# A change to a kernel

A Trainium2 kernel in raw Bass. Each change is traced through the code before it is run; then its result is given, and at the end why.

## The inputs

The reference program's inputs, by name, type and shape:

~~~text
x: float32 [64, 32, 128]
ctx_1024: float32 [64, 257, 128]
L0_xattn_wq: float32 [128, 1024]
L0_xattn_wk: float32 [128, 1024]
L0_xattn_wv: float32 [128, 1024]
L0_xattn_wo: float32 [1024, 128]
L0_xattn_bo: float32 [128]
L0_xattn_w1: float32 [128, 512]
L0_xattn_b1: float32 [512]
L0_xattn_w2: float32 [512, 128]
L0_xattn_b2: float32 [128]
L0_xattn_ln1_g: float32 [128]
L0_xattn_ln1_b: float32 [128]
L0_xattn_ln2_g: float32 [128]
L0_xattn_ln2_b: float32 [128]
L0_attn_Wq: float32 [8, 16, 128, 64]
L0_attn_bq: float32 [8, 16, 64]
L0_attn_Wk: float32 [8, 16, 128, 64]
L0_attn_bk: float32 [8, 16, 64]
L0_attn_Wv: float32 [8, 16, 128, 64]
L0_attn_bv: float32 [8, 16, 64]
L0_attn_Wo: float32 [8, 1024, 128]
L0_attn_bo: float32 [8, 128]
L0_attn_ln1_s: float32 [8, 128]
L0_attn_ln1_b: float32 [8, 128]
L0_attn_W1: float32 [8, 128, 512]
L0_attn_b1: float32 [8, 512]
L0_attn_W2: float32 [8, 512, 128]
L0_attn_b2: float32 [8, 128]
L0_attn_ln2_s: float32 [8, 128]
L0_attn_ln2_b: float32 [8, 128]
L0_ffn_w_gate: float32 [512, 128]
L0_ffn_w_up: float32 [512, 128]
L0_ffn_w_down: float32 [128, 512]
L1_xattn_Wq: float32 [128, 128]
L1_xattn_Wk: float32 [128, 128]
L1_xattn_Wv: float32 [128, 128]
L1_xattn_Wp: float32 [128, 128]
L1_xattn_focusing_factor: float32 []
L1_attn_Wq: float32 [128, 128]
L1_attn_Wk: float32 [128, 128]
L1_attn_Wv: float32 [128, 128]
L1_ffn_router_w: float32 [128, 8]
L1_ffn_gate_proj: float32 [8, 128, 352]
L1_ffn_up_proj: float32 [8, 128, 352]
L1_ffn_down_proj: float32 [8, 352, 128]
~~~

## The kernel

This version passes the check below. Parts that the changes do not touch are left out, as marked.

~~~python
from contextlib import ExitStack, contextmanager
import numpy as np
import concourse.bass as bass
from concourse import mybir
P = 128
B, S, D = 64, 32, 128
TOK = B * S
HALF = TOK // 2
BANK = 512
F32 = mybir.dt.float32
BF16 = mybir.dt.bfloat16
F32R = mybir.dt.float32r
ACT = mybir.ActivationFunctionType
ALU = mybir.AluOpType
AX_X = mybir.AxisListType.X
LAYERS = 8
HK = 16 * 64
# ... lines 18 to 25 left out
LOG_EXP = "natural_log_exp_and_others"
# ... lines 27 to 29 left out
    def sem(name):
        held.append(nc.alloc_semaphore(prefix + name))
        return held[-1]
# ... lines 33 to 35 left out
def wait_past(eng, sem, value):
    if isinstance(value, int) and value <= 0:
        return
    eng.wait_ge(sem, value)
# ... lines 40 to 43 left out
class Chain:
    def __init__(self, eng, sem, base=0):
        self.eng, self.sem, self.base, self.n = eng, sem, base, 0
    def done(self, ins):
        ins.then_inc(self.sem, 1)
        self.n += 1
        self.eng.wait_ge(self.sem, self.base + self.n)
def bcast(ap, n):
    return ap.unsqueeze(2).broadcast_to([ap.shape[0], ap.shape[1], n])
def by_batch(ap):
    return ap.rearrange("p (b s) -> p b s", s=S)
def layernorm_all(nc, sems, ones, eps, src, dst, psum, tmp, loads=None):
    mean_ready, centred, squared, var_ready, rstd_ready, chain, done = sems
    parts = TOK // BANK
    def of(p):
        return slice(p * BANK, (p + 1) * BANK)
# ... lines 60 to 65 left out
        def _(sp):
            if loads:
                loads(sp)
        @block.tensor
        def _(pe):
            def mean(p):
                nc.tensor.matmul(mean_of(p), ones[:, :], src[:, of(p)], start=True, stop=True).then_inc(mean_ready, 1)
            def var(p):
                pe.wait_ge(squared, p + 1)
                nc.tensor.matmul(var_of(p), ones[:, :], tmp[:, of(p)], start=True, stop=True).then_inc(var_ready, 1)
# ... lines 76 to 90 left out
        def _(pool):
            for p in range(parts):
                pool.wait_ge(centred, p + 1)
                nc.gpsimd.tensor_tensor(tmp[:, of(p)], dst[:, of(p)], dst[:, of(p)], ALU.mult).then_inc(squared, 1)
# ... lines 95 to 104 left out
def l0_attention(nc, x_in, consts, layers_dram):
    with ExitStack() as ctx:
        def sb(name, shape, dt=F32):
            return ctx.enter_context(nc.sbuf_tensor("a_" + name, shape, dt))
        sem = ctx.enter_context(semaphores(nc, "a_"))
        ones, eps5, eps6 = consts["mean"], consts["eps5"], consts["eps6"]
        tile_q, tile_k, tile_v, tile_t = (ctx.enter_context(nc.psum_tensor(f"a_ps{i}", [P, HALF], F32))
# ... lines 112 to 127 left out
        w_loaded = [sem("w_loaded0"), sem("w_loaded1")]
# ... lines 129 to 131 left out
        ln_sems = [sem(n) for n in ("ln_mean", "ln_centred", "ln_squared", "ln_var", "ln_rstd", "ln_chain", "ln_normed")]
# ... lines 133 to 144 left out
        rstd, normed, affine = sem("rstd"), sem("normed"), sem("affine")
# ... lines 146 to 152 left out
        def bank(ap, j):
            return ap[:, j * BANK:(j + 1) * BANK]
# ... lines 155 to 167 left out
            def _(sp):
                with sp.Fori(0, (LAYERS - 2) // 2) as pair:
                    for par in range(2):
                        wait_ahead(sp, affine, 8 * pair + 4 * par + 4)
                        sp.dma_start(w[:, par, :], layers_dram[bass.ds(2 * pair + (par + 2), 1)].rearrange("a p c -> (a p) c")).then_inc(w_loaded[par], 16)
# ... lines 173 to 193 left out
                def mean(k):
                    pe.wait_ge(z_added, k + 1)
                    for j in range(2):
                        last = nc.tensor.matmul(bank(tile_t, j), ones[:, :], bank(z, j), start=True, stop=True)
                    last.then_inc(mean_done, 1)
                def var(k):
                    pe.wait_ge(z_squared, k + 1)
                    for j in range(2):
                        last = nc.tensor.matmul(bank(tile_t, j), ones[:, :], bank(g, j), start=True, stop=True)
                    last.then_inc(var_done, 1)
# ... lines 204 to 503 left out
                def add_residual(k, resid, z_read, part=slice(0, HALF)):
                    dve.wait_ge(gelu_done, k + 1)
                    wait_ahead(dve, affine, z_read)
                    nc.vector.scalar_tensor_tensor(out=z[:, part], in0=g[:, part], scalar=1.0, in1=resid,
                                                   op0=ALU.mult, op1=ALU.add).then_inc(z_added, 1)
                def centre(k, part=slice(0, HALF)):
                    dve.wait_ge(mean_done, k + 1)
                    nc.vector.tensor_tensor(z[:, part], z[:, part], tile_t[:, part], ALU.subtract).then_inc(z_centred, 1)
# ... lines 512 to 643 left out
TILES = TOK // P
# ... lines 645 to 647 left out
        def sb(name, shape, dt=F32):
            return ctx.enter_context(nc.sbuf_tensor("f_" + name, shape, dt))
        sem = ctx.enter_context(semaphores(nc, "f_"))
        ones, ident, eps5 = consts["mean"], consts["ident"], consts["eps5"]
        banks = [ctx.enter_context(nc.psum_tensor(f"f_ps{i}", [P, HALF], F32)) for i in range(4)]
        xn = sb("xn", [P, TOK])
        tmp = sb("tmp", [P, TOK])
        ln_sems = [sem(n) for n in ("ln_mean", "ln_centred", "ln_squared", "ln_var", "ln_rstd", "ln_chain", "ln_normed")]
        wf = sb("wf", [P, 3, FF])
        w_loaded = sem("w_loaded")
# ... lines 658 to 669 left out
        scale = sb("scale", [P, TILES])
# ... lines 671 to 679 left out
        chain, wsum_done, wsum_read = sem("chain"), sem("wsum_done"), sem("wsum_read")
# ... lines 681 to 697 left out
            def _(act):
                act.wait_ge(xq_turned, 1)
                turned = banks[3][:, :].bitcast(BF16).rearrange("p (t c) -> p t c", c=P)
                nc.scalar.activation(xqt[:, :, :], turned, ACT.Copy).then_inc(xq_kept, 1)
# ... lines 702 to 826 left out
EXPERTS = 8
# ... lines 828 to 838 left out
def l1_moe(nc, x_in, consts, dram):
    with ExitStack() as ctx:
        def sb(name, shape, dt=F32):
            return ctx.enter_context(nc.sbuf_tensor("m_" + name, shape, dt))
        sem = ctx.enter_context(semaphores(nc, "m_"))
        ones, ident, eps5 = consts["mean"], consts["ident"], consts["eps5"]
# ... lines 845 to 847 left out
        scratch = nc.dram_tensor("m_scratch", (EXPERTS, TOK), F32, kind="Internal").ap()
        xn = sb("xn", [P, TOK])
        tmp = sb("tmp", [P, TOK])
# ... lines 851 to 858 left out
        ln_sems = [sem(n) for n in ("ln_mean", "ln_centred", "ln_squared", "ln_var", "ln_rstd", "ln_chain", "ln_normed")]
        layernorm_all(nc, ln_sems, ones, eps5, x_in, xn, banks, tmp, first_loads)
        prob = sb("prob", [P, TILES, EXPERTS])
        rank = sb("rank", [P, TILES, EXPERTS])
        beats = sb("beats", [P, TILES, EXPERTS])
        red = sb("red", [P, TILES])
# ... lines 865 to 872 left out
        scores, chain, shifted, exped = (sem(n) for n in ("scores", "chain", "shifted", "exped"))
# ... lines 874 to 879 left out
        def bank(ap, j):
            return ap[:, j * BANK:(j + 1) * BANK]
# ... lines 882 to 884 left out
        with nc.Block() as block:
# ... lines 886 to 973 left out
            def _(act):
# ... lines 975 to 992 left out
                def keep(i):
                    act.wait_ge(w_turned, i + 1)
                    nc.scalar.activation(wt[:, i * HALF:(i + 1) * HALF], tile_o[0:EXPERTS, :], ACT.Copy).then_inc(w_kept, 1)
# ... lines 996 to 999 left out
                act.wait_ge(shifted, 1)
                nc.scalar.activation(prob[:, :, :], prob[:, :, :], ACT.Exp).then_inc(exped, 1)
# ... lines 1002 to 1015 left out
            def _(pool):
                for n in range(3 * UNITS):
# ... lines 1018 to 1020 left out
                    nc.gpsimd.tensor_tensor(hid_lo[0:fn, k % 2, c, :], hid[0:fn, k % 2, c, :], hid_hi[0:fn, k % 2, c, :],
                                            ALU.subtract).then_inc(hid_lo_done, 1)
            @block.vector
            def _(dve):
                steps = Chain(dve, chain)
                def split_tokens(p):
                    dve.wait_ge(xn_hi_done, p + 1)
                    nc.vector.tensor_tensor(bank(xn_lo, p), bank(xn, p), bank(xn_hi, p), ALU.subtract).then_inc(xn_lo_done, 1)
                def split_weights(e):
                    par = e % 2
                    dve.wait_ge(w_hi_done, e + 1)
                    nc.vector.tensor_tensor(w_lo[:, par, :], w[:, par, :], w_hi[:, par, :], ALU.subtract).then_inc(w_lo_done, 1)
                def shift_scores():
                    sc = tile_o[:, 0:TILES * EXPERTS].rearrange("p (t e) -> p t e", e=EXPERTS)
                    dve.wait_ge(scores, 1)
                    steps.done(nc.vector.tensor_reduce(red[:, :], sc, AX_X, ALU.max))
                    nc.vector.tensor_tensor(prob[:, :, :], sc, bcast(red[:, :], EXPERTS), ALU.subtract).then_inc(shifted, 1)
# ... lines 1038 to 1044 left out
                def rank_by(s):
# ... lines 1046 to 1048 left out
                    steps.done(nc.vector.tensor_tensor(rank[:, :, 0:EXPERTS - s], rank[:, :, 0:EXPERTS - s], beats[:, :, 0:EXPERTS - s],
                                                       ALU.subtract))
                def choose():
                    steps.done(nc.vector.scalar_tensor_tensor(out=prob[:, :, :], in0=rank[:, :, :], scalar=2.0, in1=prob[:, :, :],
# ... lines 1053 to 1059 left out
                def output(k):
                    half = k % 2
                    t = slice(half * HALF, (half + 1) * HALF)
# ... lines 1063 to 1067 left out
                    nc.vector.tensor_tensor(x_in[:, t], x_in[:, t], share[:, :], ALU.add).then_inc(added, 1)
# ... lines 1069 to 1075 left out
                dve.wait_ge(exped, 1)
                steps.done(normalise())
# ... lines 1078 to 1096 left out
                    if k % 2 == 0 and k // 2 + 1 < EXPERTS:
                        split_weights(k // 2 + 1)
                output(UNITS - 1)
def pack_moe(a):
    down = np.zeros((EXPERTS, 3 * P, D), np.float32)
    down[:, :EF] = a["L1_ffn_down_proj"]
    down = down.reshape(EXPERTS, 3, P, D).transpose(0, 2, 1, 3).reshape(EXPERTS, P, 3 * D)
    return {"router": a["L1_ffn_router_w"], "experts": np.ascontiguousarray(np.concatenate(
        [a["L1_ffn_gate_proj"], a["L1_ffn_up_proj"], down], axis=2))}
HEADS = 16
DH = D // HEADS
# ... lines 1108 to 1335 stand in the diff
XDH = 64
XC = XH * XDH // P
CTX = 257
MLP = 512
NORM2_MIN = 1e-24
NORM_SCALE = 2.0 ** 16
CT = 2
X_WQ, X_WVT, X_WO, X_WK, X_FIRST = 0, 1024, 2048, 3072, 4096
X_WKT = 0
X_G, X_B = 1024, 1152
# ... lines 1346 to 1355 left out
Y_SLOTS = ((0, 1), (2, 0), (1, 2))
def q_phase(nc, sem, x_in, consts, dram, w, w_loaded, vec, q_res, qn, wvo, wk_hi, wk_lo):
    with ExitStack() as inner:
        def sbi(name, shape, dt=F32):
            return inner.enter_context(nc.sbuf_tensor("x_" + name, shape, dt))
        ones, ident, eps5, back8 = consts["mean"], consts["ident"], consts["eps5"], consts["ln256"]
        banks = [inner.enter_context(nc.psum_tensor(f"x_pa{i}", [P, HALF], F32)) for i in range(4)]
        q_ps, t_ps, m_ps = banks[0:2], banks[2], banks[3]
        own_ps = (banks[0], banks[3])
        tmp = sbi("tmp", [P, TOK])
        xq = sbi("xq", [P, TOK])
        w0 = sbi("w0", [P, X_FIRST])
        sq = sbi("sq", [P, 2, HALF])
        qs = sbi("qs", [P, 2, HALF])
        rq = sbi("rq", [P, 2, XH])
        ctl = sbi("ctl", [B, D])
        lstat, lmv, lrstd = sbi("lstat", [B, 6]), sbi("lmv", [B, 2]), sbi("lrstd", [B, 1])
        kl = sbi("kl", [B, HALF])
        rl = sbi("rl", [B, XH])
        kn_last = sbi("kn_last", [P, B])
        kn_cols = sbi("kn_cols", [P, LGROUPS, 48])
        k_cols = sbi("k_cols", [P, XC, LGROUPS, 2, 16])
        vl = sbi("vl", [P, 2 * LGROUPS, D])
        s_own = sbi("s_own", [P, 2, 2, BANK])
        with nc.Block() as block:
            @block.sync
            def _(sp):
                sp.dma_start(w0[:, :], dram["xattn_w"][:, 0:X_FIRST]).then_inc(w_loaded, 16)
                sp.dma_start(w[:, :], dram["xattn_w"][:, X_FIRST:X_FIRST + X_MLP]).then_inc(w_loaded, 16)
                sp.dma_start(ctl[:, :], dram["ctx"][:, CTX - 1, :]).then_inc(w_loaded, 16)
        for k, (src, dst) in enumerate(((x_in, q_res), (q_res, xq))):
            ln_sems = [sem(f"{n}{k}") for n in ("ln_mean", "ln_centred", "ln_squared", "ln_var", "ln_rstd", "ln_chain", "ln_normed")]
            layernorm_all(nc, ln_sems, ones, eps5, src, dst, banks, tmp)
        tiles = TOK // P
# ... lines 1390 to 1397 left out
        with nc.Block() as block:
            @block.gpsimd
            def _(pool):
                nc.gpsimd.memset(kn_cols[:, :, :], 0.0).then_inc(l_cleared, 1)
                nc.gpsimd.memset(k_cols[:, :, :, :, :], 0.0).then_inc(l_cleared, 1)
# ... lines 1403 to 1488 left out
            def _(act):
                nc.scalar.preload_act_table_set(LOG_EXP)
                def square(t):
# ... lines 1492 to 1499 left out
                def keep(t):
                    act.wait_ge(q_turned, t + 1)
                    nc.scalar.activation(qn[:, :, t * P:(t + 1) * P], t_ps[:, :].rearrange("p (c t) -> p c t", t=P),
                                         ACT.Copy).then_inc(qn_kept, 1)
# ... lines 1504 to 1546 left out
            def _(dve):
# ... lines 1548 to 1554 left out
                def scale(t):
# ... lines 1556 to 1607 left out
def context_loop(nc, sem, consts, dram, w, vec, q_res, qn, wvo, wk_hi, wk_lo):
    with ExitStack() as inner:
        def sbi(name, shape, dt=F32):
            return inner.enter_context(nc.sbuf_tensor("x_" + name, shape, dt))
        def bank_of(name):
            return inner.enter_context(nc.psum_tensor("x_b_" + name, [P, BANK], F32))
        ident, eps5, back8 = consts["ident"], consts["eps5"], consts["ln256"]
# ... lines 1615 to 1620 left out
        stats, mv, rstd = sbi("stats", [P, 2 * CT, 6]), sbi("mv", [P, 2 * CT, 2]), sbi("rstd", [P, 2 * CT])
# ... lines 1622 to 1634 left out
        pairs = B // 2
# ... lines 1636 to 1890 left out
def l0_xattn(nc, x_in, consts, dram):
    with ExitStack() as ctx:
        def sb(name, shape, dt=F32):
            return ctx.enter_context(nc.sbuf_tensor("x_" + name, shape, dt))
        sem = ctx.enter_context(semaphores(nc, "x_"))
        ones, ident, eps5, back8 = consts["mean"], consts["ident"], consts["eps5"], consts["ln256"]
        w = sb("w", [P, X_MLP])
        q_res = sb("q_res", [P, TOK])
        w_loaded = sem("w_loaded")
        def vec(i):
            return w[:, X_VEC + i:X_VEC + i + 1]
        with ExitStack() as attn:
            def sba(name, shape, dt=F32):
                return attn.enter_context(nc.sbuf_tensor("x_" + name, shape, dt))
# ... lines 1905 to 1915 left out
            ln_sems = [sem(f"{n}2") for n in ("ln_mean", "ln_centred", "ln_squared", "ln_var", "ln_rstd", "ln_chain", "ln_normed")]
# ... lines 1917 to 1926 left out
            def of(t):
                return slice(t * BANK, (t + 1) * BANK)
# ... lines 1929 to 1973 left out
    packed = np.concatenate([n("wq"), rows(n("wv").T), rows(n("wo")), n("wk"), rows(n("wk").T),
                             along(n("ln1_g")), along(n("ln1_b")), col(n("bo")), col(n("b1")),
                             col(n("b2")), col(n("ln1_g")), col(n("ln1_b")), col(n("ln2_g")), col(n("ln2_b")),
                             own, n("w1"), rows(n("w2"))], axis=1)
# ... lines 1978 to 1983 left out
UT = 8
FIRST = 3
KV = D + 1
# ... lines 1987 to 1990 left out
        def sb(name, shape, dt=F32):
            return ctx.enter_context(nc.sbuf_tensor("y_" + name, shape, dt))
        sem = ctx.enter_context(semaphores(nc, "y_"))
        ones, ident, eps5, eps6 = consts["mean"], consts["ident"], consts["eps5"], consts["eps6"]
        k_tile0, k_tile1, v_tile, kv = banks = [ctx.enter_context(nc.psum_tensor(f"y_ps{i}", [P, HALF], F32)) for i in range(4)]
        k_tile = (k_tile0, k_tile1)
        xn = sb("xn", [P, TOK])
# ... lines 1998 to 2010 left out
        scale = sb("scale", [P, 2, UT])
        vs = sb("vs", [P, 2, UT, KV])
# ... lines 2013 to 2030 left out
        ln_sems = [sem(n) for n in ("ln_mean", "ln_centred", "ln_squared", "ln_var", "ln_rstd", "ln_chain", "ln_normed")]
# ... lines 2032 to 2034 left out
        def rows_of(n):
            return B if isinstance(n, int) and n == 2 else P
# ... lines 2037 to 2202 left out
            def _(pool):
                pool.wait_ge(scale_set, 3)
                pool.wait_ge(v_kept, 1)
                nc.gpsimd.tensor_tensor(vlm[:, :, :], vl[:, :].unsqueeze(1).broadcast_to([B, B, KV]),
                                        bcast(ident[0:B, 0:B], KV), ALU.mult).then_inc(spread, 1)
# ... lines 2208 to 2323 left out
    ctx = a["ctx_1024"]
    packed = np.concatenate(wt + [same_head / S, same_head / CTX, factor, ctx[:, CTX - 1].T], axis=1).astype(np.float32)
# ... lines 2326 to 2341 left out
    qkv = [a["L0_attn_" + n].transpose(0, 2, 1, 3).reshape(LAYERS, D, HK) for n in ("Wq", "Wk", "Wv")]
# ... lines 2343 to 2356 left out
            def _(sp):
                sp.dma_start(x[:, :], x_in).then_inc(x_loaded, 16)
                sp.dma_start(c[:, :], const_dram).then_inc(x_loaded, 16)
                sp.wait_ge(x_loaded, 32)
# ... lines 2361 to 2369 left out
            def _(sp):
                sp.dma_start(out, x[:, :]).then_inc(x_stored, 16)
                sp.wait_ge(x_stored, 16)
# ... lines 2373 to 2380 left out
        return nc.dram_tensor(name, arrays[name].shape, mybir.dt.from_np(arrays[name].dtype), kind="ExternalInput").ap()
    def packed(d):
        return {k: dram(k, v) for k, v in d.items()}
    x_in = dram("x_t", a["x"].reshape(TOK, D).T)
# ... lines 2385 to 2391 left out
~~~

## The check

Each version is built for the chip and then run in the instruction-level simulator with its race detector on. The run must end, and the outputs must be finite and agree with the reference within bounds. A version can fail by a data race, a semaphore race, a deadlock, NaN or inf, wrong values, a read of memory that it has not written, or a refusal by the build. The simulator fills memory that was never written with NaN and refuses most reads of bytes that still belong to an earlier tile.

## Change 1, to the kernel above

~~~diff
--- before.py
+++ after.py
@@ -1108,228 +1108,351 @@
 GROUPS = 4
 GTOK = TOK // GROUPS
 PAIR_ROWS = 2 * HEADS
-BLOCKS = 4
+BLOCKS = 8
 BPAIRS = GTOK // 2 // BLOCKS
 BCOL = BPAIRS * PAIR_ROWS
+ROW_STEP = 4
+CHUNKS = 4
+CTOK = TOK // CHUNKS
 def l1_attention(nc, x_in, consts, dram):
     with ExitStack() as ctx:
         def sb(name, shape, dt=F32):
             return ctx.enter_context(nc.sbuf_tensor("t_" + name, shape, dt))
         sem = ctx.enter_context(semaphores(nc, "t_"))
         ones, eps5 = consts["mean"], consts["eps5"]
+        ps = ctx.enter_context(nc.psum_tensor("t_ps", [P, 8 * BANK], F32))
+        scratch = [nc.dram_tensor(f"t_scratch{i}", (P, TOK), F32, kind="Internal").ap() for i in range(4)]
         xn = sb("xn", [P, TOK])
         tmp = sb("tmp", [P, TOK])
-        o_t = sb("o_t", [P, TOK])
-        scratch = [nc.dram_tensor(f"t_scratch{i}", (P, TOK), F32, kind="Internal").ap() for i in range(4)]
-        w_loaded = sem("w_loaded")
-        with ExitStack() as inner:
-            def sbi(name, shape, dt=F32):
-                return inner.enter_context(nc.sbuf_tensor("t_" + name, shape, dt))
-            wqkv = sbi("wqkv", [P, 3, P])
-            qkv_t = [tmp, sbi("k_t", [P, TOK]), sbi("v_t", [P, TOK])]
-            by_head = [sbi(n + "8", [P, HEADS, GTOK]) for n in "qkv"]
-            staged = [sbi(n + "s", [P, BCOL]) for n in "qkv"]
-            v_rows = sbi("v_rows", [P, BCOL])
-            prob = sbi("prob", [P, BCOL])
-            prob_t = sbi("prob_t", [P, BCOL])
-            red = sbi("red", [P, BPAIRS])
-            o8 = by_head[0]
-            with ExitStack() as pctx:
-                banks = [pctx.enter_context(nc.psum_tensor(f"t_ps{i}", [P, HALF], F32)) for i in range(4)]
-                ln_sems = [sem(n) for n in ("ln_mean", "ln_centred", "ln_squared", "ln_var", "ln_rstd", "ln_chain", "ln_normed")]
-                layernorm_all(nc, ln_sems, ones, eps5, x_in, xn, banks, tmp,
-                              lambda sp: sp.dma_start(wqkv[:, :, :], dram["attn1"]).then_inc(w_loaded, 16))
-                projected, kept, stored, spread, cleared = (sem(n) for n in ("projected", "kept", "stored", "spread", "cleared"))
-                with nc.Block() as block:
-                    @block.sync
-                    def _(sp):
-                        for i in range(3):
-                            sp.wait_ge(kept, 2 * i + 2)
-                            sp.dma_start(scratch[i], qkv_t[i][:, :]).then_inc(stored, 16)
-                            sp.wait_ge(stored, 16 * (i + 1))
-                            if i == 0:
-                                sp.wait_ge(cleared, 3)
-                            for g in range(GROUPS):
-                                sp.dma_start(by_head[i][32 * g:32 * g + DH, :, :],
-                                             scratch[i].rearrange("(j c) t -> c j t", c=DH)[:, :, g * GTOK:(g + 1) * GTOK]
-                                             ).then_inc(spread, 16)
-                        sp.wait_ge(spread, 16 * 3 * GROUPS)
-                    @block.gpsimd
-                    def _(pool):
-                        for t in by_head:
-                            nc.gpsimd.memset(t[:, :, :], 0.0).then_inc(cleared, 1)
-                    @block.tensor
-                    def _(pe):
-                        pe.wait_ge(w_loaded, 16)
-                        for i in range(3):
-                            for h in range(2):
-                                n = 2 * i + h
-                                if n >= 4:
-                                    pe.wait_ge(kept, n - 3)
-                                for j in range(2):
-                                    last = nc.tensor.matmul(banks[n % 4][:, j * BANK:(j + 1) * BANK], wqkv[:, i, :],
-                                                            xn[:, h * HALF + j * BANK:h * HALF + (j + 1) * BANK],
-                                                            start=True, stop=True)
-                                last.then_inc(projected, 1)
-                    @block.scalar
-                    def _(act):
-                        for n in range(6):
-                            act.wait_ge(projected, n + 1)
-                            nc.scalar.activation(qkv_t[n // 2][:, (n % 2) * HALF:(n % 2 + 1) * HALF], banks[n % 4][:, :],
-                                                 ACT.Copy).then_inc(kept, 1)
-            with ExitStack() as pctx:
-                psum_s = pctx.enter_context(nc.psum_tensor("t_scores", [P, BCOL], F32))
-                psum_o = pctx.enter_context(nc.psum_tensor("t_out", [P, BCOL], F32))
-                (q_staged, k_staged, v_staged, v_turned, scored, maxed, shifted, exped, summed, inverted, scaled,
-                 p_turned, attended) = (sem(n) for n in (
-                    "q_staged", "k_staged", "v_staged", "v_turned", "scored", "maxed", "shifted", "exped", "summed",
-                    "inverted", "scaled", "p_turned", "attended"))
-                s_used, o_free, pe_passed = sem("s_used"), sem("o_free"), sem("pe_passed")
-                gathered, o_stored = sem("gathered"), sem("o_stored")
-                def pairs(ap):
-                    return ap[:, :].rearrange("p (n r) -> p n r", r=PAIR_ROWS)
-                def heads_of(ap, i):
-                    return ap[:, :, bass.ds(i * (2 * BPAIRS), 2 * BPAIRS)].rearrange("p j (n t) -> p n j t", t=2)
-                def rows_of(ap):
-                    return ap[:, :].rearrange("p (n j t) -> p n j t", j=HEADS, t=2)
-                def turns():
-                    for s in range(BPAIRS):
-                        for g in range(GROUPS):
-                            yield g, (s + g * BPAIRS // GROUPS) % BPAIRS
-                with nc.Block() as block:
-                    @block.tensor
-                    def _(pe):
-                        def scores(i, first=False):
-                            pe.wait_ge(q_staged, i + 1)
-                            pe.wait_ge(k_staged, i + 1)
-                            if not first:
-                                pe.wait_ge(shifted, i)
-                            pe.sem_inc(pe_passed, 1)
-                            for g, n in turns():
-                                c = slice(n * PAIR_ROWS, (n + 1) * PAIR_ROWS)
-                                r = slice(32 * g, 32 * g + DH)
-                                last = nc.tensor.matmul(psum_s[32 * g:32 * g + 32, c], staged[0][r, c], staged[1][r, c],
-                                                        start=True, stop=True)
-                            last.then_inc(scored, 1)
-                        def outputs(i):
-                            pe.wait_ge(v_turned, i + 1)
-                            pe.wait_ge(p_turned, i + 1)
-                            pe.wait_ge(o_free, i + 1)
-                            pe.sem_inc(pe_passed, 1)
-                            for g, n in turns():
-                                c = slice(n * PAIR_ROWS, (n + 1) * PAIR_ROWS)
-                                r = slice(32 * g, 32 * g + 32)
-                                last = nc.tensor.matmul(psum_o[r, c], v_rows[r, c], prob_t[r, c], start=True, stop=True)
-                            last.then_inc(attended, 1)
-                        scores(0, True)
-                        with pe.Fori(0, BLOCKS - 1) as i:
-                            scores(i + 1)
-                            outputs(i)
-                        outputs(BLOCKS - 1)
-                    @block.scalar
-                    def _(act):
-                        def exponentials(i):
-                            act.wait_ge(shifted, i + 1)
-                            nc.scalar.activation(prob[:, :], prob[:, :], ACT.Exp).then_inc(exped, 1)
-                        def keep_output(i):
-                            act.wait_ge(attended, i + 1)
-                            nc.scalar.activation(heads_of(o8, i), rows_of(psum_o), ACT.Copy).then_inc(o_free, 1)
-                        act.sem_inc(o_free, 1)
-                        exponentials(0)
-                        with act.Fori(0, BLOCKS - 1) as i:
-                            exponentials(i + 1)
-                            keep_output(i)
-                        keep_output(BLOCKS - 1)
-                    @block.gpsimd
-                    def _(pool):
-                        with pool.Fori(0, BLOCKS) as i:
-                            pool.wait_ge(s_used, i + 1)
-                            nc.gpsimd.tensor_copy(rows_of(staged[0]), heads_of(by_head[0], i)).then_inc(q_staged, 1)
-                            nc.gpsimd.tensor_copy(rows_of(staged[1]), heads_of(by_head[1], i)).then_inc(k_staged, 1)
-                    @block.vector
-                    def _(dve):
-                        dve.sem_inc(s_used, 1)
-                        with dve.Fori(0, BLOCKS) as i:
-                            dve.wait_ge(scored, i + 1)
-                            nc.vector.tensor_reduce(red[:, :], pairs(psum_s), AX_X, ALU.max).then_inc(s_used, 1)
-                            dve.wait_ge(s_used, i + 2)
-                            nc.vector.tensor_tensor(pairs(prob), pairs(psum_s), bcast(red[:, :], PAIR_ROWS),
-                                                    ALU.subtract).then_inc(shifted, 1)
-                            nc.vector.tensor_copy(rows_of(staged[2]), heads_of(by_head[2], i)).then_inc(v_staged, 1)
-                            dve.wait_ge(exped, i + 1)
-                            nc.vector.tensor_reduce(red[:, :], pairs(prob), AX_X, ALU.add).then_inc(summed, 1)
-                            dve.wait_ge(summed, i + 1)
-                            nc.vector.reciprocal(red[:, :], red[:, :]).then_inc(inverted, 1)
-                            dve.wait_ge(inverted, i + 1)
-                            nc.vector.tensor_tensor(pairs(prob), pairs(prob), bcast(red[:, :], PAIR_ROWS),
-                                                    ALU.mult).then_inc(scaled, 1)
-                            dve.wait_ge(o_free, i + 1)
-                            dve.wait_ge(v_staged, i + 1)
-                            nc.vector.transpose(v_rows[:, :], staged[2][:, :]).then_inc(v_turned, 1)
-                            dve.wait_ge(scaled, i + 1)
-                            nc.vector.transpose(prob_t[:, :], prob[:, :]).then_inc(p_turned, 1)
-                    @block.sync
-                    def _(sp):
-                        sp.wait_ge(o_free, BLOCKS + 1)
-                        for g in range(GROUPS):
-                            sp.dma_start(scratch[3].rearrange("(j c) t -> c j t", c=DH)[:, :, g * GTOK:(g + 1) * GTOK],
-                                         o8[32 * g:32 * g + DH, :, :]).then_inc(o_stored, 16)
-                        sp.wait_ge(o_stored, 16 * GROUPS)
-                        sp.dma_start(o_t[:, :], scratch[3]).then_inc(gathered, 16)
-                        sp.wait_ge(gathered, 16)
-        with ExitStack() as pctx:
-            banks = [pctx.enter_context(nc.psum_tensor(f"t_pn{i}", [P, HALF], F32)) for i in range(4)]
-            mu = sb("mu", [P, B])
-            y_ready, y_mean, y_centred, y_squared, y_var = (sem(n) for n in ("y_ready", "y_mean", "y_centred", "y_squared", "y_var"))
-            chain, var_sum, rstd_done, out_done = (sem(n) for n in ("chain", "var_sum", "rstd_done", "out_done"))
-            with nc.Block() as block:
-                @block.tensor
-                def _(pe):
-                    for ready, src, base in ((y_ready, o_t, 0), (y_squared, tmp, 2)):
-                        done = y_mean if base == 0 else y_var
+        wqkv = sb("wqkv", [P, 3, P])
+        q_t, k_t, v_t = qkv_t = [sb(n + "_t", [P, TOK]) for n in "qkv"]
+        by_head = [sb(n + "8", [P, HEADS, GTOK]) for n in "qkv"]
+        q_st, k_st = sb("qs", [P, 2, BCOL]), sb("ks", [P, 2, BCOL])
+        v_st = sb("vs", [P, BCOL])
+        v_rows = sb("v_rows", [P, 2, BCOL])
+        prob = sb("prob", [P, BCOL])
+        prob_t = sb("prob_t", [P, 2, BCOL])
+        red = sb("red", [P, BPAIRS])
+        sums = sb("sums", [P, 4, TOK // S])
+        o8, o_t, square = by_head[0], tmp, q_t
+        nb = CTOK // S
+        mean_ready, centred, squared, var_ready, logged, rstd_ready, normed = (
+            sem(n) for n in ("mean_ready", "centred", "squared", "var_ready", "logged", "rstd_ready", "normed"))
+        w_loaded, cleared = sem("w_loaded"), sem("cleared")
+        projected, kept, spread = ([sem(what + n) for n in "qkv"] for what in ("projected_", "kept_", "spread_"))
+        stored = [[sem(f"stored_{n}{p}") for p in range(4)] for n in "qkv"]
+        q_staged, k_staged, v_staged, v_turned, scored, maxed, shifted, exped, summed, inverted, scaled, p_turned, attended, o_kept = (
+            sem(n) for n in ("q_staged", "k_staged", "v_staged", "v_turned", "scored", "maxed", "shifted", "exped", "summed",
+                             "inverted", "scaled", "p_turned", "attended", "o_kept"))
+        o_stored = sem("o_stored")
+        o_loaded = [sem(f"o_loaded{c}") for c in range(CHUNKS)]
+        y_set, y_summed, y_mean, mu_set, y_centred, y_squared, sq_summed, y_var, y_logged, y_rstd, y_normed, out_done = (
+            sem(n) for n in ("y_set", "y_summed", "y_mean", "mu_set", "y_centred", "y_squared", "sq_summed", "y_var", "y_logged",
+                             "y_rstd", "y_normed", "out_done"))
+        def bank(n):
+            return ps[:, n * BANK:(n + 1) * BANK]
+        def of(p):
+            return slice(p * BANK, (p + 1) * BANK)
+        def scores_of(i):
+            return ps[:, i % 2 * BCOL:(i % 2 + 1) * BCOL]
+        out_ps = ps[:, 4 * BANK:4 * BANK + BCOL]
+        mean_ps, var_ps = bank(6), bank(7)
+        def pairs(ap):
+            return ap.rearrange("p (n r) -> p n r", r=PAIR_ROWS)
+        def heads_of(ap, i):
+            return ap[:, :, i * 2 * BPAIRS:(i + 1) * 2 * BPAIRS].rearrange("p j (n t) -> p n j t", t=2)
+        def rows_of(ap):
+            return ap.rearrange("p (n j t) -> p n j t", j=HEADS, t=2)
+        def turns():
+            for s in range(BPAIRS):
+                for g in range(GROUPS):
+                    yield g, (s + g * BPAIRS // GROUPS) % BPAIRS
+        def chunk(ap, c):
+            return ap[:, :].rearrange("p (g t) -> p g t", g=GROUPS)[:, :, c * P:(c + 1) * P]
+        def packed(ap, c):
+            return ap[:, of(c)].rearrange("p (g t) -> p g t", g=GROUPS)
+        def rows_in(g):
+            return slice(32 * g, 32 * (g + 1), ROW_STEP)
+        def in_scratch(i, g, first, last):
+            return scratch[i].rearrange("(j c) t -> c j t", c=DH)[:, :, g * GTOK + first:g * GTOK + last]
+        with nc.Block() as block:
+            @block.sync
+            def _(sp):
+                sp.dma_start(wqkv[:, :, :], dram["attn1"]).then_inc(w_loaded, 16)
+                def store(i, p):
+                    sp.wait_ge(kept[i], p + 1)
+                    sp.dma_start(scratch[i][:, of(p)], qkv_t[i][:, of(p)]).then_inc(stored[i][p], 16)
+                def by_heads(i, p):
+                    sp.wait_ge(stored[i][p], 16)
+                    sp.wait_ge(cleared, i + 1)
+                    sp.dma_start(by_head[i][rows_in(p), :, :], in_scratch(i, p, 0, GTOK)).then_inc(spread[i], 16)
+                store(0, 0)
+                store(0, 1)
+                store(1, 0)
+                by_heads(0, 0)
+                store(0, 2)
+                store(1, 1)
+                by_heads(0, 1)
+                by_heads(1, 0)
+                store(0, 3)
+                store(1, 2)
+                by_heads(0, 2)
+                by_heads(1, 1)
+                store(1, 3)
+                by_heads(0, 3)
+                store(2, 0)
+                by_heads(1, 2)
+                store(2, 1)
+                by_heads(1, 3)
+                store(2, 2)
+                by_heads(2, 0)
+                store(2, 3)
+                for p in range(1, 4):
+                    by_heads(2, p)
+                def store_output(first, last):
+                    for g in range(GROUPS):
+                        sp.dma_start(in_scratch(3, g, first, last), o8[rows_in(g), :, first:last]).then_inc(o_stored, 16)
+                stores = 0
+                for c in range(CHUNKS):
+                    if c < CHUNKS - 1:
+                        sp.wait_ge(o_kept, 2 * c + 2)
+                        store_output(c * P, (c + 1) * P)
+                        stores += GROUPS
+                    else:
                         for h in range(2):
-                            pe.wait_ge(ready, h + 1)
-                            for j in range(2):
-                                last = nc.tensor.matmul(banks[base + h][:, j * BANK:(j + 1) * BANK], ones,
-                                                        src[:, h * HALF + j * BANK:h * HALF + (j + 1) * BANK],
-                                                        start=True, stop=True)
-                            last.then_inc(done, 1)
-                @block.scalar
-                def _(act):
-                    nc.scalar.preload_act_table_set(LOG_EXP)
-                    for h in range(2):
-                        t = slice(h * HALF, (h + 1) * HALF)
-                        act.wait_ge(y_centred, h + 1)
-                        nc.scalar.activation(tmp[:, t], o_t[:, t], ACT.Square).then_inc(y_squared, 1)
-                    act.wait_ge(var_sum, 2)
-                    nc.scalar.activation(mu[:, :], mu[:, :], ACT.Ln, bias=eps5, scale=1.0 / S).then_inc(rstd_done, 1)
-                    act.wait_ge(rstd_done, 1)
-                    nc.scalar.activation(mu[:, :], mu[:, :], ACT.Exp, scale=-0.5).then_inc(rstd_done, 1)
-                @block.vector
-                def _(dve):
-                    c = Chain(dve, chain)
-                    nb = HALF // S
-                    for h in range(2):
-                        t = slice(h * HALF, (h + 1) * HALF)
-                        nc.vector.tensor_tensor(o_t[:, t], o_t[:, t], xn[:, t], ALU.add).then_inc(y_ready, 1)
-                    for h in range(2):
-                        t = slice(h * HALF, (h + 1) * HALF)
-                        dve.wait_ge(y_mean, h + 1)
-                        dve.wait_ge(y_ready, h + 1)
-                        c.done(nc.vector.tensor_reduce(mu[:, h * nb:(h + 1) * nb], by_batch(banks[h][:, :]), AX_X, ALU.add))
-                        c.done(nc.vector.tensor_scalar(mu[:, h * nb:(h + 1) * nb], mu[:, h * nb:(h + 1) * nb], 1.0 / S, None, ALU.mult))
-                        nc.vector.tensor_tensor(by_batch(o_t[:, t]), by_batch(o_t[:, t]), bcast(mu[:, h * nb:(h + 1) * nb], S),
-                                                ALU.subtract).then_inc(y_centred, 1)
-                    dve.wait_ge(y_centred, 2)
-                    for h in range(2):
-                        dve.wait_ge(y_var, h + 1)
-                        nc.vector.tensor_reduce(mu[:, h * nb:(h + 1) * nb], by_batch(banks[2 + h][:, :]), AX_X, ALU.add).then_inc(var_sum, 1)
-                    dve.wait_ge(rstd_done, 2)
-                    for h in range(2):
-                        t = slice(h * HALF, (h + 1) * HALF)
-                        c.done(nc.vector.tensor_tensor(by_batch(o_t[:, t]), by_batch(o_t[:, t]),
-                                                       bcast(mu[:, h * nb:(h + 1) * nb], S), ALU.mult))
-                        nc.vector.tensor_tensor(x_in[:, t], x_in[:, t], o_t[:, t], ALU.add).then_inc(out_done, 1)
+                            sp.wait_ge(o_kept, 2 * c + 1 + h)
+                            store_output(c * P + h * (P // 2), c * P + (h + 1) * (P // 2))
+                            stores += GROUPS
+                    sp.wait_ge(o_stored, 16 * stores)
+                    sp.dma_start(packed(o_t, c), chunk(scratch[3], c)).then_inc(o_loaded[c], 16)
+            @block.gpsimd
+            def _(pool):
+                for t in by_head:
+                    nc.gpsimd.memset(t[:, :, :], 0.0).then_inc(cleared, 1)
+                for i in range(BLOCKS):
+                    if i == 0:
+                        pool.wait_ge(spread[0], 16 * GROUPS)
+                    wait_past(pool, scored, i - 1)
+                    nc.gpsimd.tensor_copy(rows_of(q_st[:, i % 2, :]), heads_of(by_head[0], i)).then_inc(q_staged, 1)
+                    if i == 0:
+                        pool.wait_ge(spread[1], 16 * GROUPS)
+                    nc.gpsimd.tensor_copy(rows_of(k_st[:, i % 2, :]), heads_of(by_head[1], i)).then_inc(k_staged, 1)
+            @block.tensor
+            def _(pe):
+                def mean(p):
+                    nc.tensor.matmul(bank(p), ones, x_in[:, of(p)], start=True, stop=True).then_inc(mean_ready, 1)
+                def var(p):
+                    pe.wait_ge(squared, p + 1)
+                    nc.tensor.matmul(bank(4 + p), ones, tmp[:, of(p)], start=True, stop=True).then_inc(var_ready, 1)
+                def project(i, p):
+                    pe.wait_ge(normed, p + 1)
+                    if i == 2:
+                        pe.wait_ge(kept[0], p + 1)
+                    nc.tensor.matmul(bank(4 + p if i == 1 else p), wqkv[:, i, :], xn[:, of(p)],
+                                     start=True, stop=True).then_inc(projected[i], 1)
+                def scores(i):
+                    pe.wait_ge(q_staged, i + 1)
+                    pe.wait_ge(k_staged, i + 1)
+                    wait_past(pe, shifted, i - 1)
+                    out = scores_of(i)
+                    for g, n in turns():
+                        c = slice(n * PAIR_ROWS, (n + 1) * PAIR_ROWS)
+                        r = slice(32 * g, 32 * g + 32)
+                        last = nc.tensor.matmul(out[r, c], q_st[r, i % 2, c], k_st[r, i % 2, c], start=True, stop=True)
+                    last.then_inc(scored, 1)
+                def outputs(i):
+                    pe.wait_ge(v_turned, i + 1)
+                    pe.wait_ge(p_turned, i + 1)
+                    wait_past(pe, o_kept, i)
+                    for g, n in turns():
+                        c = slice(n * PAIR_ROWS, (n + 1) * PAIR_ROWS)
+                        r = slice(32 * g, 32 * g + 32)
+                        last = nc.tensor.matmul(out_ps[r, c], v_rows[r, i % 2, c], prob_t[r, i % 2, c], start=True, stop=True)
+                    last.then_inc(attended, 1)
+                def batch_mean(c):
+                    pe.wait_ge(y_summed, c + 1)
+                    wait_past(pe, mu_set, c)
+                    nc.tensor.matmul(mean_ps[:, 0:nb], ones, sums[:, 0, c * nb:(c + 1) * nb], start=True, stop=True).then_inc(y_mean, 1)
+                def batch_var(c):
+                    pe.wait_ge(sq_summed, c + 1)
+                    wait_past(pe, y_logged, c)
+                    nc.tensor.matmul(var_ps[:, 0:nb], ones, sums[:, 2, c * nb:(c + 1) * nb], start=True, stop=True).then_inc(y_var, 1)
+                for p in range(4):
+                    mean(p)
+                for p in range(4):
+                    var(p)
+                pe.wait_ge(w_loaded, 16)
+                project(0, 0)
+                project(0, 1)
+                project(1, 0)
+                project(0, 2)
+                project(1, 1)
+                project(0, 3)
+                project(1, 2)
+                project(1, 3)
+                for p in range(4):
+                    project(2, p)
+                pe.wait_ge(kept[1], 4)
+                pe.wait_ge(kept[2], 4)
+                scores(0)
+                scores(1)
+                outputs(0)
+                scores(2)
+                outputs(1)
+                scores(3)
+                outputs(2)
+                scores(4)
+                batch_mean(0)
+                outputs(3)
+                scores(5)
+                outputs(4)
+                scores(6)
+                batch_var(0)
+                batch_mean(1)
+                outputs(5)
+                scores(7)
+                outputs(6)
+                outputs(7)
+                batch_var(1)
+                batch_mean(2)
+                batch_var(2)
+                batch_mean(3)
+                batch_var(3)
+            @block.scalar
+            def _(act):
+                def keep(i, p):
+                    act.wait_ge(projected[i], p + 1)
+                    nc.scalar.activation(qkv_t[i][:, of(p)], bank(p), ACT.Copy).then_inc(kept[i], 1)
+                def exponentials(i):
+                    act.wait_ge(shifted, i + 1)
+                    nc.scalar.activation(prob[:, :], prob[:, :], ACT.Exp).then_inc(exped, 1)
+                def keep_output(i):
+                    act.wait_ge(attended, i + 1)
+                    nc.scalar.activation(heads_of(o8, i), rows_of(out_ps), ACT.Copy).then_inc(o_kept, 1)
+                def squares(c):
+                    act.wait_ge(y_centred, c + 1)
+                    nc.scalar.activation(square[:, of(c)], o_t[:, of(c)], ACT.Square).then_inc(y_squared, 1)
+                def rstd(c):
+                    act.wait_ge(y_var, c + 1)
+                    r = sums[:, 3, c * nb:(c + 1) * nb]
+                    nc.scalar.activation(r, var_ps[:, 0:nb], ACT.Ln, bias=eps5, scale=1.0 / S).then_inc(y_logged, 1)
+                    act.wait_ge(y_logged, c + 1)
+                    nc.scalar.activation(r, r, ACT.Exp, scale=-0.5).then_inc(y_rstd, 1)
+                nc.scalar.preload_act_table_set(LOG_EXP)
+                for p in range(4):
+                    act.wait_ge(centred, p + 1)
+                    nc.scalar.activation(tmp[:, of(p)], xn[:, of(p)], ACT.Square).then_inc(squared, 1)
+                for p in range(4):
+                    act.wait_ge(var_ready, p + 1)
+                    nc.scalar.activation(tmp[:, of(p)], bank(4 + p), ACT.Ln, bias=eps5).then_inc(logged, 1)
+                    act.wait_ge(logged, p + 1)
+                    nc.scalar.activation(tmp[:, of(p)], tmp[:, of(p)], ACT.Exp, scale=-0.5).then_inc(rstd_ready, 1)
+                for i in (0, 2):
+                    for p in range(4):
+                        keep(i, p)
+                exponentials(0)
+                for i in range(1, 5):
+                    exponentials(i)
+                    keep_output(i - 1)
+                squares(0)
+                exponentials(5)
+                keep_output(4)
+                rstd(0)
+                exponentials(6)
+                keep_output(5)
+                squares(1)
+                exponentials(7)
+                keep_output(6)
+                keep_output(7)
+                rstd(1)
+                squares(2)
+                rstd(2)
+                squares(3)
+                rstd(3)
+            @block.vector
+            def _(dve):
+                def turn_v(i):
+                    if i == 0:
+                        dve.wait_ge(spread[2], 16 * GROUPS)
+                    wait_past(dve, v_turned, i)
+                    nc.vector.tensor_copy(rows_of(v_st[:, :]), heads_of(by_head[2], i)).then_inc(v_staged, 1)
+                    dve.wait_ge(v_staged, i + 1)
+                    wait_past(dve, attended, i - 1)
+                    nc.vector.transpose(v_rows[:, i % 2, :], v_st[:, :]).then_inc(v_turned, 1)
+                def softmax(i):
+                    s = pairs(scores_of(i))
+                    dve.wait_ge(scored, i + 1)
+                    nc.vector.tensor_reduce(red[:, :], s, AX_X, ALU.max).then_inc(maxed, 1)
+                    dve.wait_ge(maxed, i + 1)
+                    wait_past(dve, p_turned, i)
+                    nc.vector.tensor_tensor(pairs(prob[:, :]), s, bcast(red[:, :], PAIR_ROWS), ALU.subtract).then_inc(shifted, 1)
+                    dve.wait_ge(exped, i + 1)
+                    nc.vector.tensor_reduce(red[:, :], pairs(prob[:, :]), AX_X, ALU.add).then_inc(summed, 1)
+                    dve.wait_ge(summed, i + 1)
+                    nc.vector.reciprocal(red[:, :], red[:, :]).then_inc(inverted, 1)
+                    dve.wait_ge(inverted, i + 1)
+                    nc.vector.tensor_tensor(pairs(prob[:, :]), pairs(prob[:, :]), bcast(red[:, :], PAIR_ROWS), ALU.mult).then_inc(scaled, 1)
+                    dve.wait_ge(scaled, i + 1)
+                    wait_past(dve, attended, i - 1)
+                    nc.vector.transpose(prob_t[:, i % 2, :], prob[:, :]).then_inc(p_turned, 1)
+                def batches(ap, c):
+                    return by_batch(ap[:, of(c)])
+                def stat(k, c):
+                    return sums[:, k, c * nb:(c + 1) * nb]
+                def add_residual(c):
+                    dve.wait_ge(o_loaded[c], 16)
+                    nc.vector.tensor_tensor(packed(o_t, c), packed(o_t, c), chunk(xn, c), ALU.add).then_inc(y_set, 1)
+                    dve.wait_ge(y_set, c + 1)
+                    nc.vector.tensor_reduce(stat(0, c), batches(o_t, c), AX_X, ALU.add).then_inc(y_summed, 1)
+                def centre(c):
+                    dve.wait_ge(y_mean, c + 1)
+                    nc.vector.tensor_scalar(stat(1, c), mean_ps[:, 0:nb], 1.0 / S, None, ALU.mult).then_inc(mu_set, 1)
+                    dve.wait_ge(mu_set, c + 1)
+                    nc.vector.tensor_tensor(batches(o_t, c), batches(o_t, c), bcast(stat(1, c), S), ALU.subtract).then_inc(y_centred, 1)
+                def add_squares(c):
+                    dve.wait_ge(y_squared, c + 1)
+                    nc.vector.tensor_reduce(stat(2, c), batches(square, c), AX_X, ALU.add).then_inc(sq_summed, 1)
+                def finish(c):
+                    dve.wait_ge(y_rstd, c + 1)
+                    nc.vector.tensor_tensor(batches(o_t, c), batches(o_t, c), bcast(stat(3, c), S), ALU.mult).then_inc(y_normed, 1)
+                    dve.wait_ge(y_normed, c + 1)
+                    nc.vector.tensor_tensor(chunk(x_in, c), chunk(x_in, c), packed(o_t, c), ALU.add).then_inc(out_done, 1)
+                for p in range(4):
+                    dve.wait_ge(mean_ready, p + 1)
+                    nc.vector.tensor_tensor(xn[:, of(p)], x_in[:, of(p)], bank(p), ALU.subtract).then_inc(centred, 1)
+                for p in range(4):
+                    dve.wait_ge(rstd_ready, p + 1)
+                    nc.vector.tensor_tensor(xn[:, of(p)], xn[:, of(p)], tmp[:, of(p)], ALU.mult).then_inc(normed, 1)
+                for p in range(4):
+                    dve.wait_ge(projected[1], p + 1)
+                    nc.vector.tensor_copy(k_t[:, of(p)], bank(4 + p)).then_inc(kept[1], 1)
+                turn_v(0)
+                for i in range(BLOCKS):
+                    softmax(i)
+                    if i + 1 < BLOCKS:
+                        turn_v(i + 1)
+                    if i == 3:
+                        add_residual(0)
+                    if i == 4:
+                        centre(0)
+                    if i == 5:
+                        add_squares(0)
+                        add_residual(1)
+                    if i == 6:
+                        finish(0)
+                        centre(1)
+                    if i == 7:
+                        add_squares(1)
+                        add_residual(2)
+                finish(1)
+                centre(2)
+                add_squares(2)
+                finish(2)
+                add_residual(3)
+                centre(3)
+                add_squares(3)
+                finish(3)
+                dve.wait_ge(out_done, CHUNKS)
 def pack_attn1(a):
     return {"attn1": np.ascontiguousarray(np.stack([a["L1_attn_W" + n].T for n in "qkv"], axis=1))}
 XH = 16
~~~

### Trace

1. Hunks, in order.
 - Constants: `BLOCKS` goes from 4 to 8, so `BPAIRS` = 512/2/8 = 32 and `BCOL` = 1024. `ROW_STEP`, `CHUNKS` = 4 and `CTOK` = 512 are new.
 - PSUM becomes one tensor `ps`, 8 banks. SBUF gains `q_t`, two-slot `q_st`, `k_st`, `v_rows`, `prob_t`, and `sums`. `o_t` aliases `tmp`, `square` aliases `q_t`, `o8` aliases `by_head[0]`.
 - `layernorm_all` is replaced by inline code, three blocks merge into one, and the loops are unrolled.
 - SP stores, spreads and reloads in pieces, with per-piece semaphores.
 - The final normalisation runs in four chunks of 16 batches, interleaved with attention.

2. Space. Old per-partition KiB: 24 (`xn`, `tmp`, `o_t`) + 1.5 + 16 + 96 + 24 + 24 = 185.5 plus small tiles. New: 16 + 1.5 + 24 + 96 + 16 + 4 + 8 + 4 + 8 + 1 = 178.5 plus 128 bytes. It shrinks. PSUM is 8 × 2 KiB, as the old four two-bank tensors took. About 61 semaphores are named here, under the 256 on the core, of which some are reserved.

3. Layer norm. `mean(p)` writes bank p; DVE waits `mean_ready` p+1 and writes `xn`. ACT squares into `tmp` after `centred`, and PE `var(p)` writes bank 4+p after `squared`. ACT `Ln` overwrites `tmp[:, of(p)]`: is PE still reading it? `act.wait_ge(var_ready, p + 1)` says that matmul finished. Exp waits `logged`. DVE multiplies after `rstd_ready`, which by chain implies that `centred` landed and the square has read `xn`.

4. Projections. `project(0,p)` reuses bank p: `normed` p+1 follows DVE's read of it. `project(1,p)` uses bank 4+p, whose `Ln` read precedes `normed`. `project(2,p)` reuses bank p under `kept[0]` p+1. ACT `keep` reads `bank(p)` for i in (0, 2); DVE copies k from `bank(4 + p)`. Indices match. Before `scores(0)`, `kept[1]` and `kept[2]` at 4 free all eight banks.

5. Spread. `store(i,p)` covers columns 512p to 512p+511, which is group p since `GTOK` = `BANK`. `by_heads` waits `stored[i][p]` 16 and `cleared` i+1. Could a shared count on `spread[i]` mislead? Its waits ask only for 64, all four DMAs in full. Destination rows are 32p, 32p+4, ... 32p+28: eight rows, shape [8, 16, 512] on both sides. The step of four rows lies in dim 0; the Trainium skill's SBUF page demands a step of one row for compute engines, and its DMA rule takes the partition from dim 0. No compute operand uses `rows_in`. The other 24 rows of a quadrant hold memset zeros, so K = 32 adds zero terms and all staged bytes are written.

6. V and output values. The 32×32 transpose gives `v_rows[32g+r', 32n+c]` = `v_st[32g+c, 32n+r']`. Output row 32g+4c' is therefore channel c', and `store_output` reads exactly `rows_in(g)` into `(j c)` order. Values agree with the old layout.

7. Staging slots. Pool at i = 0, 1 has no wait on `scored`; i = 2 waits `scored` 1, so `scores(0)` has read slot 0; i = 7 waits 6, so `scores(5)` has read slot 1. `scores(2)` waits `shifted` 1, when DVE's last read of banks 0 and 1 is done. `v_rows` and `prob_t` at i wait `attended` i−1, covering `outputs(i−2)`. `v_st` waits `v_turned` i. `red` passes through `maxed`, `exped`, `summed`, `inverted`, `scaled`, each waited. `prob` waits `p_turned` i before reuse.

8. PSUM sharing among PE tiles. `turns` now offsets groups by 32/4 = 8 pairs, and a bank holds 16 pairs. At s = 0 the pairs are 0, 8, 16, 24: groups 0 and 1 both write the first bank from different row tiles. Before, offset 16 put each group in its own bank. Is it a conflict? The Trainium skill's PSUM page quotes the vendor that different row tiles cannot access one bank at the same time, but its measured collision is in one bank × quadrant; here group g writes only quadrant g. This remains a risk rather than a finding. Every matmul has `start=True` and nothing accumulates, so cleared bits cost nothing.

9. `out_ps` is banks 4 and 5, `mean_ps` 6, `var_ps` 7. `outputs(i)` waits `o_kept` i. `batch_mean(c)` waits `mu_set` c, `batch_var(c)` waits `y_logged` c. Each names the engine that read the bank last.

10. Aliases. `keep_output(i)` overwrites `by_head[0]` columns 64i to 64i+63: `attended` i+1 follows PE's wait on `q_staged` i+1, so Pool has read them. Pool's later reads use other columns. `o_t` = `tmp`: the load follows `o_kept`, long after `normed`. `square` = `q_t`: `squares(c)` follows `o_loaded`, after SP waited on every `stored[0][p]`.

11. Output chunks. c = 0 waits `o_kept` 2, stores columns 0 to 127, waits `o_stored` 64 and loads. c = 2 waits 6 and 192. c = 3 waits 7, stores 384 to 447, then 8, stores 448 to 511, and waits 16 × 20 = 320. Earlier stores were fully waited for, so no partial count is confused. `packed` and `chunk` are both [128, 4, 128]; four batches per group give `nb` = 16 contiguous batches.

12. Statistics. Summing over S first and then multiplying by the mean matrix gives the same mean after 1/S; variance likewise through `scale=1.0 / S`. Slices of `sums` are disjoint. In-place steps on `o_t` wait `y_set`, then `y_mean`, then `y_rstd`, which implies ACT's square read. `finish` waits `y_normed`.

13. Deadlock, following the unrolled order. DVE after softmax 3 and `turn_v(4)` (needs `attended` 3) waits `o_loaded[0]`, needing `keep_output(1)`, which ACT runs after exponential 2. PE has issued `scores(4)` before `batch_mean(0)`, which then gets `y_summed` 1. Softmax 4 needs exponential 4; `turn_v(5)` needs `outputs(3)`, after `batch_mean(0)`. `centre(0)` feeds `squares(0)`, ahead of exponential 5, and DVE runs `centre(0)` before softmax 5. `rstd(0)` needs `batch_var(0)`, after `scores(6)` and needing `add_squares(0)`, done before softmax 6. `squares(1)` before exponential 7 needs `centre(1)`, before softmax 7. At the tail `finish(1)` waits `rstd(1)`, after `keep_output(7)` and `batch_var(1)`; `batch_mean(3)` waits `add_residual(3)`, which follows `finish(2)`, fed by `batch_var(2)` ahead of it. No cycle.

14. Operands. Pool touches only SBUF, DVE and ACT read fp32 PSUM, and no instruction has two PSUM inputs. `semaphores` is partly left out; its release behaviour is unseen.

15. Weighing. No unordered access, stuck wait or wrong index was found. The riskiest access is ACT writing `o8` while Pool still stages from the same buffer, closed by `pe.wait_ge(q_staged, i + 1)` ahead of `attended`. The shared bank of step 8 is the remaining doubt. The forecast is a pass.

Verdict before the run: it passes the check (chance of passing: 83 in 100).

### Result

The version passed the check.

## Why change 1 passed

A near version failed with a semaphore race:

~~~text
SemaphoreRace: SP (I-14481) increments semaphore 147:t_o_loaded from 48 to 64 and is not ordered after DVE (I-16969)'s wait for it >= 48, which can be met by SP (I-14469) (incremented it to 48) and also by this update: on hardware the wait may pass after either.
~~~

From that version to this one:

~~~diff
--- before.py
+++ after.py
@@ -1145,5 +1145,6 @@
             sem(n) for n in ("q_staged", "k_staged", "v_staged", "v_turned", "scored", "maxed", "shifted", "exped", "summed",
                              "inverted", "scaled", "p_turned", "attended", "o_kept"))
-        o_stored, o_loaded = sem("o_stored"), sem("o_loaded")
+        o_stored = sem("o_stored")
+        o_loaded = [sem(f"o_loaded{c}") for c in range(CHUNKS)]
         y_set, y_summed, y_mean, mu_set, y_centred, y_squared, sq_summed, y_var, y_logged, y_rstd, y_normed, out_done = (
             sem(n) for n in ("y_set", "y_summed", "y_mean", "mu_set", "y_centred", "y_squared", "sq_summed", "y_var", "y_logged",
@@ -1224,6 +1225,5 @@
                             stores += GROUPS
                     sp.wait_ge(o_stored, 16 * stores)
-                    sp.dma_start(packed(o_t, c), chunk(scratch[3], c)).then_inc(o_loaded, 16)
-                sp.wait_ge(o_loaded, 16 * CHUNKS)
+                    sp.dma_start(packed(o_t, c), chunk(scratch[3], c)).then_inc(o_loaded[c], 16)
             @block.gpsimd
             def _(pool):
@@ -1401,5 +1401,5 @@
                     return sums[:, k, c * nb:(c + 1) * nb]
                 def add_residual(c):
-                    dve.wait_ge(o_loaded, 16 * (c + 1))
+                    dve.wait_ge(o_loaded[c], 16)
                     nc.vector.tensor_tensor(packed(o_t, c), packed(o_t, c), chunk(xn, c), ALU.add).then_inc(y_set, 1)
                     dve.wait_ge(y_set, c + 1)
~~~

The easiest place to break is the reload of `o_t`: SP issues four loads and never waits for one before issuing the next. `o_loaded = [sem(f"o_loaded{c}") for c in range(CHUNKS)]` with `dve.wait_ge(o_loaded[c], 16)` gives each wait one possible producer, and 16 is that load's full count.

The near version counts all four on one `o_loaded`. The message names the increment from 48 to 64 against DVE's wait for 48, which is `add_residual(2)` with 16 × 3. The code shows why only this pair. Load 1 follows `o_kept` 4, hence `outputs(3)`, which PE issues after `batch_mean(0)`, itself held by `y_summed` 1; load 2 likewise follows `batch_mean(1)`. Load 3 follows `o_kept` 8, hence `outputs(7)`, but `batch_mean(2)` stands after `outputs(7)`. Nothing puts DVE's wait, or load 2's increments, before load 3's increments.

The deciding rule is in the message: a wait must not be satisfiable by an update that is ordered neither after the wait nor after the increments that it counts. The Trainium skill's DMA page supports it: two DMAs in flight on one semaphore can fill a count before the earlier data has landed, and completion is not in issue order.

The dropped `sp.wait_ge(o_loaded, 16 * CHUNKS)` is covered by DVE waiting for every `o_loaded[c]`.

The trace in hindsight. The forecast was right, but the trace did not test the place the near version broke. Step 11 proves the `o_stored` totals (64, 192, 320) and step 13 uses `o_loaded[0]` only for deadlock; no step asks whether load 3 could meet the wait for load 2. Step 15 ranks the `o8` overwrite as riskiest, which its quoted line does close.

Recounted: 178.5 KiB plus 128 bytes, 61 semaphores, 20 stores, and the unrolled order of step 13.

Step 8's doubt is settled for the checker only: row tiles sharing a bank in different quadrants drew no report, and the chip was not run. Step 14 left `semaphores` open; the build and run accepted it.

To carry over. When a change lets one queue issue several DMAs without waiting between them, check for each consumer's wait whether a later DMA's increments on the same semaphore are ordered after that wait or after the increments that it counts; here only the last of four loads was not.
